# A change to a kernel

A Trainium2 kernel in Tile. Each change is traced through the code before it is run; then its result is given, and at the end why.

## The inputs

From the reference program:

~~~python
kernel_name = 'mk_prb_d1_jaxref_r8_84e0dd'
~~~

The reference program's inputs, by name, type and shape:

~~~text
L0_attn_x: float32 [4, 512, 256]
L0_attn_Wq: float32 [256, 256]
L0_attn_Wk: float32 [64, 256]
L0_attn_Wv: float32 [64, 256]
L0_attn_Wp: float32 [256, 256]
L0_ffn_gate_w: float32 [16, 256]
L0_ffn_w_gate_up: float32 [16, 256, 352]
L0_ffn_w_down: float32 [16, 176, 256]
L0_ffn_shared_gate_up: float32 [256, 704]
L0_ffn_shared_down: float32 [352, 256]
~~~

## The kernel

This version passes the check below. Parts that the changes do not touch are left out, as marked.

~~~python
import heapq
from contextlib import ExitStack
import numpy as np
import concourse.bass as bass
import concourse.tile as tile
from concourse import mybir
from concourse._compat import with_exitstack
from concourse.bass_types import dram_disjoint_views
from concourse.masks import make_identity
F32 = mybir.dt.float32
I32 = mybir.dt.int32
BF16 = mybir.dt.bfloat16
AF = mybir.ActivationFunctionType
ALU = mybir.AluOpType
AX = mybir.AxisListType
P = 128
B, T, H = 4, 512, 256
NT = T // P
NTT = B * NT
NH = H // P
G, C, D = 4, 4, 16
SLOT = 32
# ... lines 23 to 38 stand in the diff
MASKED = -1e30
WHOLE = 1.5 * 2**23
class Plan:
    ENGINES = ("PE", "DVE", "ACT", "POOL", "SP")
# ... lines 43 to 49 stand in the diff
        self.ops = {}
        self.rooms = {pool: list(range(n)) for pool, n in rooms.items()}
        self.at = {}
    def op(
        self, key, engine, cost, run, after=(), takes=(), gives=(), wait=0.0, dense=0.0, form="",
    ):
        assert key not in self.ops, key
        self.ops[key] = dict(
            key=key, engine=engine, cost=cost, run=run, after=sorted(set(after), key=str),
            takes=list(takes), gives=list(gives), wait=wait, dense=dense, form=form,
        )
    def starts(self, turns, users):
        ops, after_turn, start = self.ops, {}, {}
        for i, k in enumerate(turns):
            after_turn[k] = start[k] = i * self.TURN
        left = {k: len(o["after"]) for k, o in ops.items()}
        line = [k for k in ops if left[k] == 0]
        for k in line:
            for u in users.get(k, ()):
                left[u] -= 1
                if left[u] == 0:
# ... lines 71 to 73 left out
        for k in reversed(line):
            o = ops[k]
            if k not in start:
                end = after_turn[k] + self.LAST + o["cost"] + o["wait"]
                end = min([end, *(start[u] for u in users.get(k, ()))])
                start[k] = end - o["cost"] - o["wait"] - self.LATENCY[o["engine"]]
        return start
    def order(self, turns):
        ops = self.ops
        left, users, readers = {}, {}, {}
# ... lines 84 to 92 left out
        free = {pool: dict.fromkeys(n, 0.0) for pool, n in self.rooms.items()}
        ready = {e: [] for e in self.ENGINES}
# ... lines 95 to 99 left out
        done, turn = [], 0
        fast, window, dense_in, form = False, 0, 0.0, ""
# ... lines 102 to 106 left out
        while events:
            now = events[0][0]
            while events and events[0][0] <= now + 1e-9:
                _, _, kind, k = heapq.heappop(events)
# ... lines 111 to 117 left out
            for e in self.ENGINES:
# ... lines 119 to 136 left out
                if e == "PE":
# ... lines 138 to 141 left out
                    form = o["form"]
                    dense_in += o["dense"]
                    turn += 1
# ... lines 145 to 149 left out
                seen = end + self.LATENCY[e] + o["wait"]
                for u in users.get(k, ()):
                    left[u] -= 1
                    at = end if ops[u]["engine"] == e and not o["wait"] else seen
                    seen_at[u] = max(seen_at[u], at)
                    if left[u] == 0:
                        n += 1
                        heapq.heappush(events, (seen_at[u], n, "ready", u))
                for name in o["gives"]:
                    readers[name] -= 1
                    if readers[name] == 0:
                        n += 1
                        heapq.heappush(events, (seen, n, "free", name))
        assert len(done) == len(ops), (turns[turn:], free)
        return done
def turns_of(text):
    keys = (word.split(".") for word in text.split())
    return [(name, *map(int, numbers)) for name, *numbers in keys]
TURNS = turns_of("""
# ... lines 169 to 200 stand in the diff
    dram = ctx.enter_context(tc.tile_pool(name="dram", bufs=1, space=bass.MemoryType.DRAM))
    psum = ctx.enter_context(tc.tile_pool(name="psum", bufs=1, space=bass.MemoryType.PSUM))
    def sbuf(name, shape, dtype=F32):
        return const.tile([P, *shape], dtype, name=name)
    banks = [psum.tile([P, T], F32, name=f"bank_{i}") for i in range(8)]
# ... lines 206 to 212 stand in the diff
    plan = Plan({"bank": 8} | {k: n for k, (n, _) in shapes.items()})
    def bank(*name):
        return banks[plan.at["bank", *name]]
    def buf(pool, *name):
        return bufs[pool][plan.at[(pool, *name)]]
# ... lines 218 to 224 stand in the diff
    x_d = dram.tile([NB + B * T, H], F32, name="x_d")
    y_d = dram.tile([NB + TOPK * B * T, H], F32, name="y_d")
    y_of = dram_disjoint_views(y_d, NB)
    ident, not_after, ones = sbuf("ident", [P]), sbuf("not_after", [P], BF16), sbuf("ones", [P], BF16)
    mask = sbuf("mask", [T])
    minus_half = sbuf("minus_half", [NT])
    passing = sbuf("passing", [2 * HEADS * D])
    junks = [sbuf("junk", [T]), passing[:, :T]]
    junk, turns_of_junk = junks[0], iter(range(B * NT * G * C))
    straight = passing[:, : HEADS * D].rearrange("p (h d) -> p h d", d=D)
    crossed = passing[:, HEADS * D :].rearrange("p (h d) -> p h d", d=D)
    picks = bufs["yt"][0].rearrange("p k (t e) -> p k t e", e=E)
    going_on = bufs["yt"][1][:, 0, :]
    work = bufs["yt"][1][:, 1, :].rearrange("p (t e) -> p t e", e=E)
    others = bufs["yt"][2][:, 0, :].rearrange("p (t e) -> p t e", e=E)
    both, until = (bufs["xr"][m].bitcast(BF16)[:, : NTT * E] for m in range(2))
    going_on = going_on.bitcast(BF16)[:, : NTT * E]
    turned_logits = [bufs["ys"][b][:, :P] for b in range(B)]
    tops, places_of = sbuf("tops", [TOPK, NTT]), sbuf("places_of", [TOPK, NTT])
    exps, end = sbuf("exps", [NTT, E + 1]), sbuf("end", [2, E])
    share = sbuf("share", [TOPK, NTT])
    row_of, block_of = sbuf("row_of", [TOPK, NTT], BF16), sbuf("block_of", [TOPK, NTT], BF16)
    behind_halves, owner = sbuf("behind_halves", [1]), sbuf("owner", [1], I32)
# ... lines 248 to 275 stand in the diff
    def counted(name, shape, pattern, base=0, step=0, dtype=F32):
        whole = sbuf(f"{name}_i", shape, I32)
        nc.gpsimd.iota(whole, pattern=pattern, base=base, channel_multiplier=step)
        t = sbuf(name, shape, dtype)
        nc.gpsimd.tensor_copy(t, whole)
        counts[name] = t
    def pads_of_heads(of):
        for t in of:
            nc.gpsimd.memset(t, 0.0)
            nc.gpsimd.memset(t[:, C * G :, D : D + 1], 1.0)
# ... lines 286 to 291 stand in the diff
            nc.gpsimd.memset(t[:, :, :, D : D + 1], 0.5)
    def masks():
        nc.gpsimd.memset(mask, 0.0)
        nc.gpsimd.affine_select(
            out=mask[:, T - P :],
            in_=mask[:, T - P :],
            compare_op=ALU.is_ge,
            fill=MASKED,
# ... lines 300 to 317 left out
    def numbers():
# ... lines 319 to 323 left out
        counted("behind", [1], [[1, 1]], base=NB, step=1)
    def scratch(name, b, shape, dtype=F32):
        if (name, b) not in small:
            small[name, b] = sbuf(f"{name}_{b}", shape, dtype)
        return small[name, b]
    def moments(b, t):
        mv = scratch("mv", b, [NT, 2])
        st = scratch("st", t % 2, [6])
        nc.vector.bn_stats(st, xn[b][:, t, :])
        nc.vector.bn_aggr(mv[:, t, :], st)
    def variances(b, t):
        nc.vector.tensor_scalar(
            scratch("rstd", b, [NT])[:, t], scratch("mv", b, [NT, 2])[:, t, 1], EPS, None, ALU.add
        )
    def roots(b, t):
        rstd = scratch("rstd", b, [NT])[:, t]
        nc.gpsimd.tensor_tensor(rstd, rstd, minus_half[:, t], ALU.pow)
    def shifts(b, t):
        nc.vector.scalar_tensor_tensor(
            out=scratch("shift", b, [NT])[:, t],
            in0=scratch("mv", b, [NT, 2])[:, t, 0],
            scalar=-1.0,
            in1=scratch("rstd", b, [NT])[:, t],
            op0=ALU.mult,
            op1=ALU.mult,
# ... lines 349 to 355 stand in the diff
            nc.gpsimd.tensor_scalar(x_t, x_t, rstd, shift, ALU.mult, ALU.add)
    def norm_stored(b):
        nc.sync.dma_start(
            out=x_d[NB + b * T : NB + (b + 1) * T].rearrange("(t p) h -> p t h", p=P), in_=xn[b]
        )
    def nothing_stored():
        for rows_d in (x_d, y_d):
            nc.sync.dma_start(
                out=rows_d[:NB], in_=bufs["qk"][-1][:NB, :8, :].rearrange("p g s -> p (g s)")
# ... lines 365 to 367 left out
    def norm_turned(b, m):
        of = tiles_of(b, m)
        tp = bank("xnT", b, m)[:, : NH * len(of) * P].rearrange("p (c t) -> p c t", c=NH)
        for i, t in enumerate(of):
            for c in range(NH):
                nc.tensor.transpose(
                    tp[:, c, i * P : (i + 1) * P], xn[b][:, t, c * P : (c + 1) * P], ident
                )
    def norm_kept(b, m):
        of = tiles_of(b, m)
        nc.scalar.copy(
            xnT[:, :, b * T + of[0] * P : b * T + (of[-1] + 1) * P],
            bank("xnT", b, m)[:, : NH * len(of) * P].rearrange("p (c t) -> p c t", c=NH),
# ... lines 381 to 399 left out
    def choose(m):
        tiles = slice(m * NTT // 2, (m + 1) * NTT // 2)
        logits = bank("lg", m)[:, : 2 * P].rearrange("p (n s) -> p n s", s=SLOT)[:, :, :E]
        scored, rest = work[:, tiles], others[:, tiles]
        def wide(a):
# ... lines 405 to 464 left out
    def rows_of_choices():
        rank = bank("rank")
        total = rank[:, NTT * E : (NTT + 1) * E]
        over, taken, odd, first, onward = (
# ... lines 469 to 507 left out
    def owners():
# ... lines 509 to 519 left out
    def hot_rows(k):
        flat = buf("pr", "marks", k).rearrange("p g q -> p (g q)").bitcast(BF16)
        return flat[:, : NTT * P].rearrange("p (t r) -> p t r", r=P)
    def hot_blocks(k):
        flat = buf("pr", "marks", k).rearrange("p g q -> p (g q)").bitcast(BF16)
        flat, n = flat[:, NTT * P :], NTT * NB
# ... lines 526 to 535 left out
    def blocks_marked(k):
        marked, plain = hot_blocks(k)
        size = [P, NTT, NB]
# ... lines 539 to 562 left out
        nc.vector.tensor_copy(goals, bank("table")[:, NB : 2 * NB])
        nc.vector.tensor_tensor(goals, goals, bank("table")[:, :NB], ALU.add)
# ... lines 565 to 568 left out
        nc.vector.tensor_tensor(goals, goals, counts["blocks"], ALU.max)
# ... lines 570 to 580 left out
    def rotate(n):
        half, t = D // 2, n % NT
# ... lines 583 to 593 left out
        nc.vector.tensor_tensor(buf("qk", n)[:, :, :D], straight, crossed, ALU.add)
# ... lines 595 to 597 left out
    def q_turned(n):
        tq, qk = bank("qT", n), buf("qk", n)
# ... lines 600 to 607 left out
    def k_turned(n):
        qk = buf("qk", n)
# ... lines 610 to 615 left out
    def scores(n, first):
        w, qT, kT = (n % NT + 1) * P, buf("qT", n), buf("kT", n // NT)
        for c in range(first, first + SCORED[n % NT]):
            at = slice((c - first) * w, (c - first + 1) * w)
            for g in range(G):
                rows = slice(g * SLOT, g * SLOT + D)
# ... lines 622 to 624 left out
    def maximum(n, c, g):
        i = n % NT
        w, first = (i + 1) * P, c - c % SCORED[i]
# ... lines 628 to 637 left out
    def maxima_turned(n):
        for m in range(NT):
            rows = slice(m * SLOT, (m + 1) * SLOT)
# ... lines 641 to 643 left out
    def scores_turned(n, j):
        qT, kT = buf("qT", n), buf("kT", n // NT)
        for g in range(G):
            rows = slice(g * SLOT, g * SLOT + D + 1)
# ... lines 648 to 677 left out
    def normalise(n):
        at = buf("avs", n).rearrange("p (r x s) -> p r x s", r=C // NH, s=SLOT)
# ... lines 680 to 713 left out
    def shared_parts(b, k):
# ... lines 715 to 717 left out
        if k == SK - 1:
            rest = bank("s64", b)
            return hs[:SR, k, :], rest[:SR], rest[SR : 2 * SR]
        at = b % 2 * 2 * SQ
        ends = bank("s32", b // 2)
        return hs[SR : SR + SQ, SK - 1, :], ends[at : at + SQ], ends[at + SQ : at + 2 * SQ]
    def shared_tanh(b, k):
        hs, gate, _ = shared_parts(b, k)
        nc.scalar.activation(hs, gate, AF.Tanh, scale=0.5)
    def shared_gate(b, k):
        hs, gate, _ = shared_parts(b, k)
        nc.vector.scalar_tensor_tensor(
            out=hs, in0=hs, scalar=1.0, in1=gate, op0=ALU.add, op1=ALU.mult
        )
    def shared_up(b, k):
        hs, _, up_of = shared_parts(b, k)
        nc.vector.tensor_tensor(hs, hs, up_of, ALU.mult)
    def shared_silu(b, k):
        hs, gate, _ = shared_parts(b, k)
        nc.scalar.activation(hs, gate, AF.Silu)
    def up_kept(b, k):
        nc.scalar.copy(buf("pr", "up", b)[:, k, :], bank("su", b, k))
    def doubled(b, k):
        hs, _, up_of = shared_parts(b, k)
        nc.vector.scalar_tensor_tensor(
            out=hs,
            in0=hs,
            scalar=2.0,
            in1=up_of if k >= SK - 1 else buf("pr", "up", b)[:, k, :],
            op0=ALU.mult,
            op1=ALU.mult,
        )
# ... lines 750 to 756 stand in the diff
            m = min(P, SI - k * P)
            nc.tensor.matmul(
                o,
                buf("hs", n // NT)[:m, k, tokens(n)],
                w_sd_sb[:m, k, :],
                start=(k == 0),
                stop=False,
            )
        for k in range(NH):
            nc.tensor.matmul(
                o, buf("attnT", n)[:, k * P : (k + 1) * P], w_p_sb[:, k, :], start=False, stop=(k == NH - 1)
            )
    def place_of(n):
        return xn[n // NT][:, n % NT, :]
    def add_input(n, base):
        nc.vector.scalar_tensor_tensor(
            out=place_of(n), in0=bank("o", n)[:, :H], scalar=0.5, in1=base, op0=ALU.mult, op1=ALU.add
        )
    def results_in(n):
        nc.sync.dma_start(
            out=buf("yt", n),
            in_=y_d[NB:].rearrange("(k t p) h -> t p k h", k=TOPK, p=P)[n],
        )
    def results_added(n, other):
        for k in range(TOPK):
            nc.vector.scalar_tensor_tensor(
                out=other,
                in0=buf("yt", n)[:, k, :],
                scalar=share[:, k, n : n + 1],
                in1=other,
                op0=ALU.mult,
                op1=ALU.add,
            )
    def written(n):
# ... lines 791 to 835 stand in the diff
        h, gu = inner(k), bank("gu", k)
        nc.vector.scalar_tensor_tensor(
            out=h, in0=h, scalar=1.0, in1=gu[:, :I], op0=ALU.add, op1=ALU.mult
# ... lines 839 to 881 stand in the diff
        nc.gpsimd.indirect_dma_start(
            out=y_of[k],
            out_offset=bass.IndirectOffsetOnAxis(ap=goal[:, k : k + 1], axis=0),
            in_=buf("ys", "y", k),
            in_offset=None,
        )
    WARM = 4
    ASIDE = (0, 1, 2)
# ... lines 890 to 896 stand in the diff
        ("pads_of_heads", 2.2, lambda: pads_of_heads(bufs["qk"][:3])),
        ("last_pads_of_heads", 0.75, lambda: pads_of_heads(bufs["qk"][3:])),
        ("pads_of_values", 1.3, pads_of_values), ("pads_of_maxima", 0.5, pads_of_maxima),
        ("masks", 1.5, masks), ("places", 0.4, lambda: counted("places", [E], [[1, E]])),
        ("for_ranks", 1.9, for_ranks), ("numbers", 2.0, numbers),
    )):
        op((key,), "POOL", cost, run, after=[("root", 0, NT - 1)] * (m > 0))
    op(("nothing",), "SP", 1.0, nothing_stored, after=[("last_pads_of_heads",)], wait=2.0)
    op(("begun",), "SP", 0.0, lambda: None, wait=1.8)
    for m in range(WARM):
        op(
            ("warm", m), "PE", 0.86, warmed, m, dense=0.8,
# ... lines 909 to 921 stand in the diff
            of = range(NT)[ts]
            t = of[0]
            op(
# ... lines 925 to 936 stand in the diff
                ("xnT", b, m), "PE", 0.22 * len(tiles_of(b, m)), norm_turned, b, m, dense=0.2,
                after=[("norm", b, t) for t in tiles_of(b, m)], takes=[("bank", "xnT", b, m)],
            )
            op(
                ("xnTs", b, m), "ACT", 0.26 if b == 0 else 0.48, norm_kept, b, m,
                after=[("xnT", b, m)], gives=[("bank", "xnT", b, m)],
            )
        op(
            ("stored", b), "SP", 0.5, norm_stored, b, wait=3.6,
            after=[("norm", b, t) for t in range(NT)],
        )
        op(
            ("lgT", b), "PE", 0.45, logits_turned, b, form="cols32", dense=0.4,
            after=[*turned[b], ("w_in",)],
            takes=[("bank", "lgT", b)],
# ... lines 952 to 956 left out
    for m in range(2):
        op(
            ("lg", m), "PE", 0.22, logits, m, dense=0.2,
            after=[("lgTs", 2 * m + b) for b in range(2)], takes=[("bank", "lg", m)],
# ... lines 961 to 969 left out
    op(
        ("rank",), "PE", 0.35, ranks, dense=0.3, after=[("until",)],
        takes=[("bank", "rank")],
# ... lines 973 to 978 left out
    for k in range(TOPK):
        op(
            ("at", k), "DVE", 1.9, blocks_marked, k,
            after=[("rows",), ("numbers",)], takes=[("pr", "marks", k)],
        )
        op(
            ("hot", k), "DVE", 2.2, rows_marked, k, after=[("at", k)],
        )
        op(
            ("enter", k), "PE", 1.1, entered, k, dense=0.5,
            after=[("hot", k)] + [("enter", 0)] * k,
            takes=[("bank", "table")] * (k == 0), gives=[("pr", "marks", k)],
        )
    op(
        ("table",), "DVE", 1.3, table_kept, after=[("enter", TOPK - 1)],
        gives=[("bank", "table")],
    )
    blocks_done = [("res", k) for k in range(NB)]
    for n in range(NTT):
        b, i = n // NT, n % NT
        mine = turned[b]
        op(
            ("proj", n), "PE", 1.285, project, n, dense=1.28,
            after=[turned[b][i if b == 0 else i // 2], ("w_in",)], takes=[("bank", "proj", n)],
# ... lines 1003 to 1013 stand in the diff
            ("kT", n), "PE", 0.11, k_turned, n, dense=0.1,
            after=[("rot", n)], takes=[("bank", "kT", n)], gives=[("qk", n)],
        )
        op(
            ("kTs", n), "ACT", 0.155, k_kept, n, gives=[("bank", "kT", n)],
            after=[("kT", n)] + [("kTs", b * NT)] * (i > 0), takes=[("kT", b)] * (i == 0),
        )
        op(
            ("qT", n), "PE", 0.435, q_turned, n, dense=0.43, after=[("rot", n)],
            takes=[("bank", "qT", n), ("qT", n), ("mx", n)], gives=[("qk", n)],
        )
        op(
            ("qTs", n), "ACT", 0.48, q_kept, n,
            after=[("qT", n)], gives=[("bank", "qT", n)],
# ... lines 1028 to 1030 left out
        for c in range(0, C, together):
            op(
                ("sc", n, c), "PE", (0.225, 0.435, 0.65, 0.86)[i] * together, scores, n, c,
                form="rows32", dense=0.1 * (i + 1) * together, after=[("qTs", n), *keys],
                takes=[("bank", "sc", n, c, g) for g in range(G)], gives=[("qT", n), ("kT", b)],
# ... lines 1036 to 1043 left out
        op(
            ("mxT", n), "DVE", 0.87, maxima_turned, n, after=found,
            takes=[("mxT", n)], gives=[("mx", n)],
        )
        op(
            ("placed", n), "ACT", 0.5, maxima_placed, n,
            after=[("mxT", n)], gives=[("mxT", n)], wait=5.0,
        )
        for q, j in enumerate([i, *range(i)]):
            op(
                ("st", n, j), "PE", 0.86, scores_turned, n, j, form="rows32", dense=0.45,
                after=[("placed", n), *keys],
                takes=[("bank", "st", n, j, g) for g in range(G)] + [("pr", n, j)],
# ... lines 1057 to 1072 left out
        for q, j in enumerate([*range(i), i]):
            op(
# ... lines 1075 to 1077 left out
                takes=[("bank", "av", n)] * (q == 0), gives=[("pr", n, j), ("v", b)],
            )
            last = ("sum", n, j)
        op(
            ("avs", n), "DVE", 0.74, sums_turned, n, after=[last],
            takes=[("avs", n)], gives=[("bank", "av", n)],
        )
        op(
            ("attn", n), "DVE", 0.75, normalise, n, after=[("avs", n)],
            takes=[("attn", n)], gives=[("avs", n)],
        )
        op(
            ("attnT", n), "DVE", 0.4, attn_turned, n, after=[("attn", n)],
            takes=[("attnT", n)], gives=[("attn", n)],
        )
        op(
            ("o", n), "PE", 2.16, project_back, n, dense=2.0,
            after=[("attnT", n)] + [("su*", b, k) for k in range(SK + 1)],
            takes=[("bank", "o", n)], gives=[("attnT", n), ("hs", b)],
        )
        late = n in LATE
        op(
            ("xr", n), "SP", 0.5, input_again, n, wait=2.3, takes=[("xr", n)],
            after=[("attn", n)] if not late else [("yt", n)],
        )
        op(
            ("yt", n), "SP", 0.5, results_in, n, wait=3.5,
# ... lines 1105 to 1107 left out
        if not late:
# ... lines 1109 to 1116 left out
            op(("out", n), "SP", 0.5, written, n, after=[("fin", n)], wait=2.5)
        else:
# ... lines 1119 to 1126 left out
            op(("out", n), "SP", 0.5, written, n, after=[("in", n)], wait=2.5)
    for b in range(B):
        mine = turned[b]
        ends = ("s32", b // 2)
        if b % 2:
            op(
# ... lines 1133 to 1135 left out
                takes=[("bank", *ends)] + [("hs", b)] * (b > 1),
            )
        for k in range(SK + 1):
# ... lines 1139 to 1147 left out
            else:
                op(
                    gate, "PE", 1.72, shared_half, "sg", b, k, dense=1.7,
                    after=[*mine, ("w_sg",)] + [ends] * (b > 2),
                    takes=[("bank", *gate)] + [("hs", b)] * (k == 0 and b < 3),
                )
                op(
                    up_of, "PE", 1.72, shared_half, "su", b, k, dense=1.7,
                    after=[*mine, ("w_su",), gate] + [("suk", b, 0)] * (k > 0 and b in ASIDE),
                    takes=[("bank", *up_of)],
# ... lines 1158 to 1160 left out
            if b in ASIDE:
# ... lines 1162 to 1167 left out
                else:
                    op(
                        ("sgt", b, k), "ACT", 0.49, shared_tanh, b, k, after=[*started, ("exps",)],
                    )
                    op(
                        ("sg*", b, k), "DVE", 0.6, shared_gate, b, k, after=[("sgt", b, k)],
                    )
                if apart:
                    op(
                        ("suk", b, k), "ACT", 0.48, up_kept, b, k, after=[up_of],
                        takes=[("pr", "up", b)] * (k == 0), gives=[("bank", *up_of)],
                    )
                op(
                    ("su*", b, k), "DVE", 0.6, doubled if early else shared_up, b, k,
                    after=[("suk", b, k) if apart else up_of, ("silu" if early else "sg*", b, k)],
                    gives=[("pr", "up", b) if apart else ("bank", *up_of)],
                )
                continue
            op(
                ("sgt", b, k), "ACT", 0.49, shared_tanh, b, k, after=[*started, ("exps",)],
            )
            op(
                ("sg*", b, k), "DVE", 0.75, shared_gate, b, k, after=[("sgt", b, k)],
                gives=[("bank", *gate)],
            )
            op(
# ... lines 1194 to 1254 stand in the diff
    ):
        setup()
        for o in run:
            o["run"]()
def _rotation():
    half = D // 2
    inv = (np.float32(1.0) / np.float32(10000.0) ** (np.arange(half, dtype=np.float32) / np.float32(half)))
    ang = np.arange(T, dtype=np.float32)[:, None] * inv.astype(np.float32)[None, :]
    c, s = np.cos(ang), np.sin(ang)
    return np.concatenate([c, c], 1).astype(np.float32), np.concatenate([-s, s], 1).astype(np.float32)
def kernel(**inputs):
    import concourse.bacc as bacc
    from concourse.bass_utils import run_bass_kernel_spmd
    a = {k.removeprefix("L0_"): np.asarray(v) for k, v in inputs.items()}
    wq = a["attn_Wq"].reshape(G, C, D, H).transpose(3, 1, 0, 2).reshape(H, G * C * D)
# ... lines 1270 to 1299 stand in the diff
    args = [
        nc.dram_tensor(k, v.shape, mybir.dt.from_np(v.dtype), kind="ExternalInput").ap()
        for k, v in arrays.items()
    ]
    out = nc.dram_tensor("out", (B, T, H), F32, kind="ExternalOutput").ap()
    with tile.TileContext(nc) as tc:
        tile_attn_moe_block(tc, *args, out)
    r = run_bass_kernel_spmd(nc, [arrays], core_ids=[0])
    return r.results[0]["out"]
~~~

## The check

Each version is built for the chip and then run in the instruction-level simulator with its race detector on. The run must end, and the outputs must be finite and agree with the reference within bounds. A version can fail by a data race, a semaphore race, a deadlock, NaN or inf, wrong values, a read of memory that it has not written, or a refusal by the build. The simulator fills memory that was never written with NaN and refuses most reads of bytes that still belong to an earlier tile. Tile gives a tile its slot at its first write; tiles of one tag take their slots in the order in which the code first writes them, while other ready work may be reordered; a deadlock over slots is found when the kernel is built. The race detector takes semaphore waits and drains, with what follows from them, as order. Queue order serves between TensorE's matmuls and transposes, except in the row-tile case below; on another engine it does not order a compute instruction's write after an earlier compute instruction's read, whatever the distance. It also counts as data races, when nothing orders them, two engines on one PSUM bank and 32-partition quadrant, reads included; two matmuls from different row tiles of one tiling mode into one bank and quadrant; and two Pool instructions in which different Q7 cores both read or both write the same 16 partitions, the cores being counted from each operand's start partition. A wait on an engine's compute instruction covers its earlier compute instructions. Most reads of SBUF or PSUM bytes last written under another tensor's name are refused, padding included.

## Change 1, to the kernel above

~~~diff
--- before.py
+++ after.py
@@ -23,16 +23,16 @@
 HEADS = G * C + G
 NQK = HEADS * D
 NV = G * D
-E, TOPK, I, IR = 16, 2, 176, 64
-IM = I - IR
+E, TOPK, I = 16, 2, 176
 SI = 2 * I
 SK = -(-SI // P)
 SM = SI // P * P
 SR = (SI - SM) * 2 // 3
 SQ = SI - SM - SR
 NPROJ = NQK + NV + SLOT
-WE = NH * SI + 2 * H
 R, Q = P // 2, P // 4
+NR, NI = H // R, -(-I // R)
+WE = NR * SI + NI * H
 NHALF = B * T * TOPK // R
 NB = NHALF // 2 + E * Q // P
 EPS = 1e-5
@@ -43,7 +43,7 @@
     LATENCY = {"PE": 0.2, "DVE": 0.12, "ACT": 0.19, "POOL": 0.12, "SP": 0.1}
     SPAN, DENSE, WAKE = 3.4, 1.25, 0.06
     CHANGE = {
-        "": 0.17, "rows32": 0.21, "cols64": 0.16, "cols32": 0.14, "rows64": 0.16, "rows64_cols32": 0.14
+        "": 0.16, "rows32": 0.21, "cols64": 0.16, "cols32": 0.14, "rows64": 0.16, "rows64_cols32": 0.14
     }
     TURN, LAST = 0.85, 1000.0
     def __init__(self, rooms):
@@ -169,32 +169,28 @@
 warm.0 warm.1 xnT.0.0 warm.2 xnT.0.1 xnT.0.3 proj.0 xnT.0.2 proj.3 proj.2 xnT.1.1 lgT.0 xnT.1.0
 proj.1 sg.1.0 lgT.1 xnT.2.0 qT.3 kT.0 qT.0 lg.0 xnT.3.0 xnT.2.1 warm.3 kT.3 xnT.3.1 sc.0.0 lgT.2
 lgT.3 lg.1 sg.1.1 qT.2 sg.2.0 su.2.0 kT.2 kT.1 rank sg.0.0 sg.0.1 sg.2.1 su.2.1 s64.1 su.0.0 su.1.0
-s64.0 enter.0 enter.1 su.1.1 su.0.1 sc.2.1 s32.0 sc.2.0 s64.2 xsT.0 proj.4 xsT.1 gu.0 gu.1 sc.2.3
-xsT.3 xsT.2 hT.0 gu.2 y.0 z.0 sc.2.2 st.0.0 gu.3 sc.3.1 xsT.5 kT.4 qT.1 hT.1 xsT.4 sc.1.0 y.1 z.1
-proj.6 st.2.2 sc.1.2 gu.4 gu.5 st.2.1 proj.5 sc.3.2 xsT.6 xsT.7 hT.2 gu.6 y.2 z.2 sc.3.0 st.2.0 gu.7
-sc.3.3 xsT.9 kT.6 hT.3 qT.5 xsT.8 sum.2.0 sum.2.1 sum.2.2 sum.0.0 st.1.0 y.3 gu.8 gu.9 z.3 st.1.1
-hT.4 xsT.10 o.2 kT.5 xsT.11 qT.4 sc.5.2 st.3.1 sum.1.0 sum.1.1 st.3.0 sc.4.0 gu.10 y.4 gu.11 z.4
-st.3.3 hT.5 proj.7 y.5 z.5 st.3.2 sc.5.0 proj.8 xsT.13 kT.7 proj.10 qT.6 xsT.12 sum.3.0 sum.3.1
-sum.3.2 sc.6.3 gu.12 gu.13 sum.3.3 xsT.14 xsT.15 hT.6 sc.6.2 y.6 z.6 sc.6.1 st.5.1 gu.14 gu.15
-st.4.0 xsT.17 xsT.16 proj.9 hT.7 qT.7 sc.6.0 y.7 z.7 st.5.0 sc.7.2 gu.16 gu.17 sc.7.0 xsT.19 o.0
-kT.8 kT.10 xsT.18 hT.8 sc.7.3 y.8 gu.18 gu.19 z.8 st.6.2 sum.5.0 sum.5.1 st.6.0 sc.7.1 hT.9 qT.9
-xsT.20 kT.9 sum.4.0 st.6.1 y.9 gu.20 z.9 sc.9.0 qT.10 xsT.21 sum.6.0 sc.9.2 sum.6.1 sum.6.2 st.7.3
-gu.21 xsT.22 st.7.2 o.5 xsT.23 hT.10 sc.10.1 st.7.0 gu.22 y.10 gu.23 z.10 sc.10.0 st.7.1 sum.7.0
-xsT.24 hT.11 proj.12 st.9.1 sum.7.1 sum.7.2 sum.7.3 sc.10.2 y.11 gu.24 z.11 sc.10.3 qT.8 xsT.25 o.3
-xsT.26 proj.11 st.9.0 sc.8.0 gu.25 proj.14 kT.11 qT.11 xsT.27 kT.12 hT.12 proj.15 kT.14 gu.26 gu.27
-y.12 z.12 sc.11.3 st.10.0 proj.13 hT.13 xsT.28 xsT.29 sc.11.2 st.10.1 sum.9.0 sum.9.1 y.13 gu.28
-z.13 sc.11.1 st.10.2 gu.29 sc.11.0 kT.13 qT.15 hT.14 xsT.31 xsT.32 o.1 y.14 z.14 kT.15 st.8.0
-sc.15.2 sum.10.0 gu.32 sc.15.1 xsT.30 qT.14 hT.16 sum.10.1 sum.10.2 y.16 z.16 sc.14.3 st.11.3 gu.30
-gu.31 sc.15.3 xsT.34 xsT.33 o.4 hT.15 sc.15.0 st.11.0 s32.1 y.15 z.15 sc.14.0 gu.33 o.7 hT.17
-st.11.1 sum.8.0 y.17 z.17 sc.14.1 st.11.2 sum.11.0 sum.11.1 st.15.3 sum.11.2 sum.11.3 st.15.1
-st.15.0 o.6 xsT.35 st.15.2 gu.34 gu.35 sc.14.2 hT.18 hT.19 qT.13 qT.12 y.19 sc.13.0 z.19 y.18 z.18
-sc.12.0 sg.3.0 o.8 sc.13.2 su.3.0 o.9 s64.3 o.10 o.11 sg.3.1 su.3.1 sum.15.0 sum.15.1 st.13.0
-sum.15.2 st.13.1 sum.15.3 st.14.2 st.12.0 sum.13.0 sum.13.1 st.14.0 st.14.1 sum.12.0 o.13 o.12
-sum.14.0 sum.14.1 sum.14.2 o.15 o.14
+s64.0 enter.0 enter.1 su.1.1 su.0.1 sc.2.1 s32.0 sc.2.0 s64.2 proj.4 xsT.0 gu.0 sc.2.3 xsT.1 hT.0
+y.0 sc.2.2 st.0.0 gu.1 sc.3.1 kT.4 qT.1 hT.1 xsT.2 sc.1.0 y.1 proj.6 st.2.2 sc.1.2 gu.2 st.2.1
+proj.5 sc.3.2 xsT.3 hT.2 y.2 sc.3.0 st.2.0 gu.3 sc.3.3 kT.6 hT.3 qT.5 xsT.4 sum.2.0 sum.2.1 sum.2.2
+sum.0.0 st.1.0 y.3 gu.4 st.1.1 hT.4 o.2 kT.5 xsT.5 qT.4 sc.5.2 st.3.1 sum.1.0 sum.1.1 st.3.0 sc.4.0
+y.4 gu.5 st.3.3 hT.5 proj.7 y.5 st.3.2 sc.5.0 proj.8 kT.7 proj.10 qT.6 xsT.6 sum.3.0 sum.3.1 sum.3.2
+sc.6.3 gu.6 sum.3.3 xsT.7 hT.6 sc.6.2 y.6 sc.6.1 st.5.1 gu.7 st.4.0 xsT.8 proj.9 hT.7 qT.7 sc.6.0
+y.7 st.5.0 sc.7.2 gu.8 sc.7.0 o.0 kT.8 kT.10 xsT.9 hT.8 sc.7.3 y.8 gu.9 st.6.2 sum.5.0 sum.5.1
+st.6.0 sc.7.1 hT.9 qT.9 kT.9 sum.4.0 st.6.1 y.9 sc.9.0 qT.10 xsT.10 sum.6.0 sc.9.2 sum.6.1 sum.6.2
+st.7.3 gu.10 st.7.2 o.5 xsT.11 hT.10 sc.10.1 st.7.0 y.10 gu.11 sc.10.0 st.7.1 sum.7.0 hT.11 proj.12
+st.9.1 sum.7.1 sum.7.2 sum.7.3 sc.10.2 y.11 sc.10.3 qT.8 xsT.12 o.3 proj.11 st.9.0 sc.8.0 gu.12
+proj.14 kT.11 qT.11 xsT.13 kT.12 hT.12 proj.15 kT.14 gu.13 y.12 sc.11.3 st.10.0 proj.13 hT.13 xsT.14
+sc.11.2 st.10.1 sum.9.0 sum.9.1 y.13 sc.11.1 st.10.2 gu.14 sc.11.0 kT.13 qT.15 hT.14 o.1 y.14 kT.15
+st.8.0 sc.15.2 sum.10.0 sc.15.1 xsT.15 qT.14 sum.10.1 sum.10.2 sc.14.3 st.11.3 gu.15 sc.15.3 xsT.16
+o.4 hT.15 sc.15.0 st.11.0 s32.1 y.15 sc.14.0 gu.16 o.7 hT.16 st.11.1 sum.8.0 y.16 sc.14.1 st.11.2
+sum.11.0 sum.11.1 st.15.3 sum.11.2 sum.11.3 st.15.1 st.15.0 o.6 xsT.17 st.15.2 gu.17 sc.14.2 hT.17
+qT.13 qT.12 sc.13.0 y.17 sc.12.0 sg.3.0 o.8 sc.13.2 su.3.0 o.9 s64.3 o.10 o.11 sg.3.1 su.3.1
+sum.15.0 sum.15.1 st.13.0 sum.15.2 st.13.1 sum.15.3 st.14.2 st.12.0 sum.13.0 sum.13.1 st.14.0
+st.14.1 sum.12.0 o.13 o.12 sum.14.0 sum.14.1 sum.14.2 o.15 o.14
 """)
 @with_exitstack
 def tile_attn_moe_block(
-    ctx: ExitStack, tc: tile.TileContext, x, w_in, w_p, w_e, w_sh, w_sd, cos, sin, out
+    ctx: ExitStack, tc: tile.TileContext, x, w_in, w_p, w_e, w_sh, w_sd, turn, out
 ):
     nc = tc.nc
     const = ctx.enter_context(tc.tile_pool(name="const", bufs=1))
@@ -206,7 +202,7 @@
     shapes = dict(
         pr=(4, [G, T]), qk=(4, [HEADS, SLOT]), qT=(3, [C, P]), kT=(2, [T]), v=(2, [NT, G, SLOT]),
         mx=(3, [SLOT]), mxT=(1, [P]), avs=(1, [T]), attn=(2, [H]), attnT=(3, [H]), hs=(3, [SK, T]), xr=(3, [H]),
-        xs=(5, [H]), we=(8, [WE]), xsT=(2, [NH, P]), h=(2, [2, I]), hT=(2, [3, P]), ys=(4, [H]),
+        xs=(3, [2, H]), we=(4, [WE]), xsT=(2, [NR, P]), h=(2, [2, NI * R]), hT=(2, [NI, P]), ys=(4, [H]),
         yt=(4, [TOPK, H]),
     )
     bufs = {k: [sbuf(f"{k}_{i}", s) for i in range(n)] for k, (n, s) in shapes.items()}
@@ -218,7 +214,8 @@
     xn = [sbuf(f"xn_{b}", [NT, H]) for b in range(B)]
     xnT = sbuf("xnT", [NH, B * T])
     w_in_sb = sbuf("w_in_sb", [NH, NPROJ])
-    cos_sb, sin_sb = sbuf("cos_sb", [NT, D]), sbuf("sin_sb", [NT, D])
+    rotation = sbuf("rotation", [2, NT, D])
+    cos_sb, sin_sb = rotation[:, 0], rotation[:, 1]
     w_sh_sb = sbuf("w_sh_sb", [NH, 2 * SI])
     w_sd_sb = sbuf("w_sd_sb", [SK, H])
     w_p_sb = sbuf("w_p_sb", [NH, H])
@@ -248,28 +245,25 @@
     goal, token = sbuf("goal", [NB], I32), sbuf("token", [NB], I32)
     counts, small = {}, {"loaded": sbuf("loaded", [NT])}
     def shared_in(cols):
-        nc.sync.dma_start(
-            out=w_sh_sb[:, :, cols], in_=w_sh.rearrange("(c p) n -> p c n", p=P)[:, :, cols]
-        )
+        nc.sync.dma_start(out=w_sh_sb[:, :, cols], in_=w_sh[:, :, cols])
     def setup():
         nc.gpsimd.memset(minus_half, -0.5)
         nc.scalar.activation(small["loaded"], minus_half, AF.Silu)
         nc.vector.memset(junk, 1.0)
-        for t in range(NT):
-            queue = (nc.sync, nc.scalar)[t % 2]
-            queue.dma_start(out=xn[0][:, t, :], in_=x[0, t * P : (t + 1) * P])
-        nc.sync.dma_start(out=xn[1], in_=x[1].rearrange("(t p) h -> p t h", p=P))
-        nc.scalar.dma_start(out=w_in_sb, in_=w_in.rearrange("(c p) n -> p c n", p=P))
+        for queue, ts in ((nc.sync, slice(0, 2)), (nc.scalar, slice(2, NT))):
+            queue.dma_start(out=xn[0][:, ts, :], in_=x[0, :, ts, :])
+        for queue, c in ((nc.sync, 0), (nc.scalar, 1)):
+            queue.dma_start(out=w_in_sb[:, c, :], in_=w_in[:, c, :])
+        nc.sync.dma_start(out=xn[1], in_=x[1])
+        nc.scalar.dma_start(out=rotation, in_=turn)
         shared_in(slice(0, SM))
-        nc.scalar.dma_start(out=cos_sb, in_=cos.rearrange("(t p) d -> p t d", p=P))
-        nc.scalar.dma_start(out=sin_sb, in_=sin.rearrange("(t p) d -> p t d", p=P))
         for b in range(2, B):
-            nc.sync.dma_start(out=xn[b], in_=x[b].rearrange("(t p) h -> p t h", p=P))
+            nc.sync.dma_start(out=xn[b], in_=x[b])
         shared_in(slice(SM, 2 * SI))
         for k in range(SK):
             m = min(P, SI - k * P)
             nc.sync.dma_start(out=w_sd_sb[:m, k, :], in_=w_sd[k * P : k * P + m, :])
-        nc.sync.dma_start(out=w_p_sb, in_=w_p.rearrange("c p n -> p c n"))
+        nc.sync.dma_start(out=w_p_sb, in_=w_p)
         make_identity(nc, ident)
     def warmed(m):
         nc.tensor.matmul(bank("warm"), ident, junk, start=True, stop=True)
@@ -286,6 +280,8 @@
     def pads_of_maxima():
         for t in bufs["mx"]:
             nc.gpsimd.memset(t, 0.0)
+        for t in bufs["h"]:
+            nc.gpsimd.memset(t[:, :, I:], 0.0)
     def pads_of_values():
         for t in bufs["v"]:
             nc.gpsimd.memset(t, 0.0)
@@ -349,7 +345,12 @@
         )
     def norm(b, t):
         x_t, at = xn[b][:, t, :], slice(t, t + 1)
-        rstd, shift = (scratch(name, b, [NT])[:, at] for name in ("rstd", "shift"))
+        rstd = scratch("rstd", b, [NT])[:, at]
+        if norm_engine(b, t) == "DVE":
+            mean = scratch("mv", b, [NT, 2])[:, at, 0]
+            nc.vector.tensor_scalar(x_t, x_t, mean, rstd, ALU.subtract, ALU.mult)
+            return
+        shift = scratch("shift", b, [NT])[:, at]
         if norm_engine(b, t) == "ACT":
             nc.scalar.activation(x_t, x_t, AF.Identity, bias=shift, scale=rstd)
         else:
@@ -750,7 +751,7 @@
     def tokens(n):
         return slice(n % NT * P, (n % NT + 1) * P)
     def input_again(n):
-        nc.sync.dma_start(out=buf("xr", n), in_=x[n // NT, tokens(n), :])
+        nc.sync.dma_start(out=buf("xr", n), in_=x[n // NT, :, n % NT, :])
     def project_back(n):
         o = bank("o", n)[:, :H]
         for k in range(SK):
@@ -791,45 +792,47 @@
         nc.sync.dma_start(out=out[n // NT, tokens(n), :], in_=place_of(n))
     def rows_in(k):
         nc.gpsimd.indirect_dma_start(
-            out=buf("xs", k),
+            out=buf("xs", k // 2)[:, k % 2, :],
             out_offset=None,
             in_=x_d,
             in_offset=bass.IndirectOffsetOnAxis(ap=token[:, k : k + 1], axis=0),
         )
-    def parts(k):
-        return (2, R, 2 * k) if k < NHALF // 2 else (4, Q, NHALF + 4 * (k - NHALF // 2))
-    def weights_in(k, m):
-        at = parts(k)[2] + m
+    def parts(p):
+        return (2, R) if p < NHALF // 4 else (4, Q)
+    def side(i):
+        return slice(i * R, (i + 1) * R)
+    def weights_in(p, m, i):
+        n, k = parts(p)[0], 2 * p + i
+        at = n * k - (0 if n == 2 else NHALF) + m
         e = nc.sync.value_load(owner[at : at + 1, 0:1], min_val=0, max_val=E - 1)
         nc.sync.dma_start(
-            out=buf("we", k, m), in_=w_e[k % 2 if k < NHALF // 2 else 0][bass.ds(e, 1)].rearrange("o p n -> (o p) n")
-        )
-    def rows_turned(k):
-        for c in range(NH):
+            out=buf("we", p, m)[side(i)], in_=w_e[bass.ds(e, 1)].rearrange("o p n -> (o p) n")
+        )
+    def rows_turned(p):
+        for c in range(NR):
             nc.tensor.transpose(
-                bank("xsT", k)[:, c * P : (c + 1) * P], buf("xs", k)[:, c * P : (c + 1) * P], ident
-            )
-    def rows_kept(k):
-        nc.scalar.copy(buf("xsT", k).rearrange("p c t -> p (c t)"), bank("xsT", k)[:, :H])
-    def up(k):
-        n, size, _ = parts(k)
-        for c in range(NH):
+                bank("xsT", p)[:, c * P : (c + 1) * P], buf("xs", p)[:, :, c * R : (c + 1) * R], ident
+            )
+    def rows_kept(p):
+        nc.scalar.copy(buf("xsT", p).rearrange("p c t -> p (c t)"), bank("xsT", p))
+    def pass_of(p, name, left, first, width, size, start, stop):
+        n, wide = parts(p)
+        for i in range(2):
+            of = slice(i * R, i * R + size)
             for m in range(n):
-                rows = slice(m * size, (m + 1) * size)
+                rows = slice(m * wide, (m + 1) * wide)
                 nc.tensor.matmul(
-                    bank("gu", k)[rows, :SI],
-                    buf("xsT", k)[:, c, rows],
-                    buf("we", k, m)[:, c * SI : (c + 1) * SI],
-                    start=(c == 0),
-                    stop=(c == NH - 1),
+                    bank(name, 2 * p + i)[rows, :width],
+                    left[of, rows],
+                    buf("we", p, m)[of, first : first + width],
+                    start=start,
+                    stop=stop,
                 )
-    def group(k):
-        return k // 2 if k < NHALF // 2 else k - NHALF // 4
-    def blocks_of(p):
-        first = 2 * p if p < NHALF // 4 else p + NHALF // 4
-        return list(enumerate(range(first, first + (2 if p < NHALF // 4 else 1))))
+    def up(p):
+        for c in range(NR):
+            pass_of(p, "gu", buf("xsT", p)[:, c, :], c * SI, SI, R, c == 0, c == NR - 1)
     def inner(k):
-        return buf("h", group(k))[:, k % 2 if k < NHALF // 2 else 0, :]
+        return buf("h", k // 2)[:, k % 2, :I]
     def up_tanh(k):
         nc.scalar.activation(inner(k), bank("gu", k)[:, :I], AF.Tanh, scale=0.5)
     def up_gate(k):
@@ -839,43 +842,16 @@
         )
         nc.vector.tensor_tensor(h, h, gu[:, I:SI], ALU.mult)
     def inner_turned(p):
-        h, hT = buf("h", p), bank("hT", p)
-        n = len(blocks_of(p))
-        h = h.rearrange("p m i -> p (m i)")
-        for m in range(n):
-            cols = slice(m * (I + IR), m * (I + IR) + IM)
-            nc.tensor.transpose(hT[:IM, (m + 1) * P : (m + 2) * P], h[:, cols], ident)
-        nc.tensor.transpose(hT[: n * IR, :P], h[:, IM : IM + n * IR], ident)
+        for c in range(NI):
+            nc.tensor.transpose(
+                bank("hT", p)[:, c * P : (c + 1) * P], buf("h", p)[:, :, c * R : (c + 1) * R], ident
+            )
     def inner_kept(p):
-        n = len(blocks_of(p))
-        flat = buf("hT", p).rearrange("p c t -> p (c t)")
-        for rows, cols in ((n * IR, slice(0, P)), (IM, slice(P, (n + 1) * P))):
-            nc.scalar.copy(flat[:rows, cols], bank("hT", p)[:rows, cols])
+        nc.scalar.copy(buf("hT", p).rearrange("p c t -> p (c t)"), bank("hT", p)[:, : NI * P])
     def down(p):
-        for i, k in blocks_of(p):
-            n, size, _ = parts(k)
-            for m in range(n):
-                rows = slice(m * size, (m + 1) * size)
-                nc.tensor.matmul(
-                    bank("y", k)[rows, :H],
-                    buf("hT", p)[:IM, 1 + i, rows],
-                    buf("we", k, m)[:IM, NH * SI : NH * SI + H],
-                    start=True,
-                    stop=False,
-                )
-    def down_rest(p):
-        for i, k in blocks_of(p):
-            n, size, _ = parts(k)
-            of = slice(i * IR, (i + 1) * IR)
-            for m in range(n):
-                rows = slice(m * size, (m + 1) * size)
-                nc.tensor.matmul(
-                    bank("y", k)[rows, :H],
-                    buf("hT", p)[of, 0, rows],
-                    buf("we", k, m)[of, NH * SI + H :],
-                    start=False,
-                    stop=True,
-                )
+        for c in range(NI):
+            size = min(R, I - c * R)
+            pass_of(p, "y", buf("hT", p)[:, c, :], NR * SI + c * H, H, size, c == 0, c == NI - 1)
     def results_kept(k):
         nc.scalar.copy(buf("ys", "y", k), bank("y", k)[:, :H])
     def results_out(k):
@@ -890,7 +866,7 @@
     LATE = (12, 13, 14)
     SCORED = [T // ((i + 1) * P) for i in range(NT)]
     def norm_engine(b, t):
-        return "POOL" if b > 0 and t % 2 else "ACT"
+        return "DVE" if b == 0 else "POOL" if t % 2 else "ACT"
     def op(key, engine, cost, run, *args, **more):
         plan.op(key, engine, cost, lambda: run(*args), **more)
     for m, (key, cost, run) in enumerate((
@@ -909,13 +885,13 @@
             after=[("begun",)] if m == 0 else [("warm", m - 1)],
             takes=[("bank", "warm")] * (m == 0), gives=[("bank", "warm")],
         )
-    ready = {1: 6.3, 2: 9.8, 3: 11.8}
+    ready = {1: 7.0, 2: 9.6, 3: 11.3}
     turned = {b: [("xnTs", b, m) for m in range(NT if b == 0 else 2)] for b in range(B)}
-    for name, at in (("w_in", 7.0), ("w_sg", 7.8), ("w_su", 13.2)):
+    for name, at in (("w_in", 5.8), ("turn", 6.5), ("w_sg", 8.0), ("w_su", 12.5)):
         op((name,), "SP", 0.0, lambda: None, wait=at)
     for b in range(B):
         for t in range(NT) if b == 0 else (0,):
-            op(("x", b, t), "SP", 0.0, lambda: None, wait=ready[b] if b else (3.2, 3.2, 3.9, 3.9)[t])
+            op(("x", b, t), "SP", 0.0, lambda: None, wait=ready[b] if b else (3.3, 3.3, 4.0, 4.0)[t])
         for t in range(NT):
             op(("mv", b, t), "DVE", 0.6, moments, b, t, after=[("x", b, t if b == 0 else 0)])
         for ts in [slice(t, t + 1) for t in range(NT)] if b == 0 else [slice(0, NT)]:
@@ -925,12 +901,13 @@
                 ("var", b, t), "DVE", 0.1, variances, b, ts, after=[("mv", b, t) for t in of]
             )
             op(("root", b, t), "POOL", 0.6, roots, b, ts, after=[("var", b, t)])
-            op(("shift", b, t), "DVE", 0.1, shifts, b, ts, after=[("root", b, t)])
+            if b > 0:
+                op(("shift", b, t), "DVE", 0.1, shifts, b, ts, after=[("root", b, t)])
             for u in of:
                 e = norm_engine(b, u)
                 op(
-                    ("norm", b, u), e, {"ACT": 0.5, "POOL": 0.54}[e], norm, b, u,
-                    after=[("shift", b, t)],
+                    ("norm", b, u), e, {"ACT": 0.5, "POOL": 0.54, "DVE": 0.33}[e], norm, b, u,
+                    after=[("shift" if b else "root", b, t)],
                 )
         for m in range(len(turned[b])):
             op(
@@ -1003,11 +980,11 @@
         )
         op(
             ("rot", n), "DVE", 1.5, rotate, n,
-            after=[("proj", n), ("pads_of_heads",), ("last_pads_of_heads",)], takes=[("qk", n)], gives=[("bank", "proj", n)],
+            after=[("proj", n), ("turn",), ("pads_of_heads",), ("last_pads_of_heads",)], takes=[("qk", n)], gives=[("bank", "proj", n)],
         )
         op(
             ("v", n), "ACT", 0.11, values_kept, n,
-                after=[("proj", n), ("pads_of_values",)] + [("v", b * NT)] * (i > 0),
+                after=[("rot", n), ("pads_of_values",)] + [("v", b * NT)] * (i > 0),
             takes=[("v", b)] * (i == 0), gives=[("bank", "proj", n)],
         )
         op(
@@ -1194,61 +1171,64 @@
                 ("su*", b, k), "DVE", 0.75, shared_up, b, k,
                 after=[up_of, ("sg*", b, k)], gives=[("bank", *up_of)],
             )
-    for k in range(NB):
-        p, first, blocks = group(k), k == blocks_of(group(k))[0][1], [k for _, k in blocks_of(group(k))]
-        form, rest = {2: ("cols64", "rows64"), 4: ("cols32", "rows64_cols32")}[parts(k)[0]]
-        loads = [("we", k, m) for m in range(parts(k)[0])]
-        for m, key in enumerate(loads):
-            op(
-                key, "SP", 1.5, weights_in, k, m, wait=5.0, after=[("owners",)], takes=[key],
-            )
-        op(
-            ("get", k), "POOL", 1.3, rows_in, k, wait=4.8,
-            after=[("table",)] + [("stored", b) for b in range(B)], takes=[("xs", k)],
-        )
-        op(
-            ("xsT", k), "PE", 0.22, rows_turned, k, dense=0.21, after=[("get", k)],
-            takes=[("bank", "xsT", k), ("xsT", k)], gives=[("xs", k)],
-        )
-        op(
-            ("xsTs", k), "ACT", 0.26, rows_kept, k, after=[("xsT", k)],
-            gives=[("bank", "xsT", k)],
-        )
-        op(
-            ("gu", k), "PE", 1.19, up, k, form=form, dense=1.17,
-            after=[("xsTs", k), *loads] + [("gu", k - 1)] * (not first),
-            takes=[("bank", "gu", k)] + [("h", p)] * first, gives=[("xsT", k)],
-        )
-        op(
-            ("gut", k), "ACT", 0.21, up_tanh, k, after=[("gu", k), ("exps",)],
-        )
-        op(("gu*", k), "DVE", 0.65, up_gate, k, after=[("gut", k)], gives=[("bank", "gu", k)])
-        if first:
-            op(
-                ("hT", p), "PE", 0.11 * (len(blocks) + 1), inner_turned, p, dense=0.1 * (len(blocks) + 1),
-                after=[("gu*", m) for m in blocks],
-                takes=[("bank", "hT", p), ("hT", p)], gives=[("h", p)],
-            )
-            op(
-                ("hTs", p), "ACT", 0.42, inner_kept, p, after=[("hT", p)],
-                gives=[("bank", "hT", p)],
-            )
-            op(
-                ("y", p), "PE", 0.435 * len(blocks), down, p, form=form, dense=0.38 * len(blocks), after=[("hTs", p)],
-                takes=[(pool, "y", m) for pool in ("bank", "ys") for m in blocks],
-            )
-            op(
-                ("z", p), "PE", 0.44, down_rest, p, form=rest, dense=0.25, after=[("y", p)],
-                gives=[("hT", p)] + [("we", m, i) for m in blocks for i in range(len(loads))],
-            )
-        op(
-            ("ys", k), "ACT", 0.26, results_kept, k, after=[("z", p)],
-            gives=[("bank", "y", k)],
-        )
-        op(
-            ("res", k), "POOL", 1.3, results_out, k, after=[("ys", k)], wait=6.5,
-            gives=[("ys", "y", k)],
-        )
+    for p in range(NB // 2):
+        blocks = range(2 * p, 2 * p + 2)
+        form = {R: "rows64", Q: "rows64_cols32"}[parts(p)[1]]
+        loads = [("we", p, m) for m in range(parts(p)[0])]
+        for key in loads:
+            for i in range(2):
+                op(
+                    (*key, i), "SP", 1.5, weights_in, p, key[-1], i, wait=5.0,
+                    after=[("owners",)] + [(*key, 0)] * i, takes=[key] * (i == 0),
+                )
+        for k in blocks:
+            op(
+                ("get", k), "POOL", 1.3, rows_in, k, wait=4.8,
+                after=[("table",)] + [("stored", b) for b in range(B)] + [("get", 2 * p)] * (k % 2),
+                takes=[("xs", p)] * (k % 2 == 0),
+            )
+        op(
+            ("xsT", p), "PE", 0.44, rows_turned, p, dense=0.42, after=[("get", k) for k in blocks],
+            takes=[("bank", "xsT", p), ("xsT", p)], gives=[("xs", p)],
+        )
+        op(
+            ("xsTs", p), "ACT", 0.48, rows_kept, p, after=[("xsT", p)],
+            gives=[("bank", "xsT", p)],
+        )
+        op(
+            ("gu", p), "PE", 2.38, up, p, form=form, dense=2.34,
+            after=[("xsTs", p)] + [(*key, i) for key in loads for i in range(2)],
+            takes=[("bank", "gu", k) for k in blocks] + [("h", p)], gives=[("xsT", p)],
+        )
+        for k in blocks:
+            op(
+                ("gut", k), "ACT", 0.21, up_tanh, k, after=[("gu", p), ("exps",), ("pads_of_maxima",)],
+            )
+            op(
+                ("gu*", k), "DVE", 0.65, up_gate, k, after=[("gut", k)], gives=[("bank", "gu", k)],
+            )
+        op(
+            ("hT", p), "PE", 0.33, inner_turned, p, dense=0.3, after=[("gu*", k) for k in blocks],
+            takes=[("bank", "hT", p), ("hT", p)], gives=[("h", p)],
+        )
+        op(
+            ("hTs", p), "ACT", 0.37, inner_kept, p, after=[("hT", p)],
+            gives=[("bank", "hT", p)],
+        )
+        op(
+            ("y", p), "PE", 1.29, down, p, form=form, dense=1.0, after=[("hTs", p)],
+            takes=[(pool, "y", k) for pool in ("bank", "ys") for k in blocks],
+            gives=[("hT", p), *loads],
+        )
+        for k in blocks:
+            op(
+                ("ys", k), "ACT", 0.26, results_kept, k, after=[("y", p)],
+                gives=[("bank", "y", k)],
+            )
+            op(
+                ("res", k), "POOL", 1.3, results_out, k, after=[("ys", k)], wait=6.5,
+                gives=[("ys", "y", k)],
+            )
     run = plan.order(TURNS)
     with tc.manual_schedule(
         engines={getattr(mybir.EngineType, e) for e in ("PE", "DVE", "Activation", "Pool", "SP")}
@@ -1270,30 +1250,29 @@
     filler = np.zeros((H, SLOT - E), np.float32)
     w_in = np.concatenate([wq, a["attn_Wk"].T, a["attn_Wv"].T, a["ffn_gate_w"].T, filler], axis=1)
     w_p = a["attn_Wp"].reshape(H, G, C // NH, NH, D).transpose(3, 1, 2, 4, 0).reshape(NH, P, H)
-    gate_up = a["ffn_w_gate_up"].reshape(E, NH, P, SI).transpose(0, 2, 1, 3).reshape(E, P, NH * SI)
-    down = a["ffn_w_down"]
-    def panels(first, rest):
-        blank = [np.zeros((E, P, H), np.float32) for _ in range(2)]
-        blank[0][:, :IM] = down[:, first : first + IM]
-        blank[1][:, rest[0] : rest[0] + IR] = down[:, rest[1] : rest[1] + IR]
-        return np.concatenate([gate_up, *blank], axis=2)
-    cos, sin = _rotation()
+    gate_up = a["ffn_w_gate_up"].reshape(E, NR, R, SI).transpose(0, 2, 1, 3).reshape(E, R, NR * SI)
+    down = np.zeros((E, NI * R, H), np.float32)
+    down[:, :I] = a["ffn_w_down"]
+    down = down.reshape(E, NI, R, H).transpose(0, 2, 1, 3).reshape(E, R, NI * H)
+    def by_rows(w):
+        return w.reshape(-1, P, w.shape[-1]).transpose(1, 0, 2)
     arrays = {
-        "x": a["attn_x"],
-        "w_in": w_in,
-        "w_p": w_p,
-        "w_e": np.stack([panels(0, (0, IM)), panels(IR, (IR, 0))]),
-        "w_sh": np.concatenate(
-            [
-                a["ffn_shared_gate_up"][:, half * SI + lo : half * SI + hi]
-                for lo, hi in ((0, SM), (SM, SM + SR), (SM + SR, SI))
-                for half in range(2)
-            ],
-            axis=1,
+        "x": a["attn_x"].reshape(B, NT, P, H).transpose(0, 2, 1, 3),
+        "w_in": by_rows(w_in),
+        "w_p": w_p.transpose(1, 0, 2),
+        "w_e": np.concatenate([gate_up, down], axis=2),
+        "w_sh": by_rows(
+            np.concatenate(
+                [
+                    a["ffn_shared_gate_up"][:, half * SI + lo : half * SI + hi]
+                    for lo, hi in ((0, SM), (SM, SM + SR), (SM + SR, SI))
+                    for half in range(2)
+                ],
+                axis=1,
+            )
         ),
         "w_sd": a["ffn_shared_down"],
-        "cos": cos,
-        "sin": sin,
+        "turn": np.stack([w.reshape(NT, P, D).transpose(1, 0, 2) for w in _rotation()], axis=1),
     }
     arrays = {f"in_{k}": np.ascontiguousarray(v) for k, v in arrays.items()}
     nc = bacc.Bacc("TRN2", target_bir_lowering=False, num_devices=1)
~~~

### Trace

1. Hunks, in order.
   - Constants: `IM` and `IR` go; `NR, NI = H // R, -(-I // R)` and a new `WE` come.
   - `CHANGE` and `TURNS`: planner cost; expert turns are now pairs 0..17 and `z` is gone.
   - Signature: `turn` replaces `cos, sin`.
   - `shapes`: `xs`, `we`, `xsT`, `h`, `hT`. `rotation` replaces two tiles.
   - `setup`: input DMAs in a partition-major layout.
   - `pads_of_maxima`: zeros `h[:, :, I:]`.
   - `norm`: a DVE form for batch 0. `input_again`: new index into `x`.
   - Experts: `rows_in`, `parts`, `weights_in`, `rows_turned`, `pass_of`, `inner_turned`, `down`.
   - Plan ops: `turn`, no `shift` for b = 0, `v` after `rot`, the pair loop.
   - Host arrays.

2. Constants. R=64, Q=32, NR=4, NI=3, SI=352. WE = 4*352 + 3*256 = 2176. NHALF = 64 and NB = 32 + 4 = 36, giving 18 pairs. SBUF change per partition: `xs` 5120 to 6144, `we` 38912 to 34816, `xsT` 2048 to 4096, `h` 2816 to 3072, `hT` unchanged at 3072. The net is -768 bytes, and `rotation` equals the two old tiles, so space closes.

3. Do host layouts match the DMAs? `x` is (B, P, NT, H), so `x[0, :, ts, :]` is [128, 2, 256] against `xn[0][:, ts, :]`; both halves cover tiles 0..3. `x[1]` is [128, 4, 256], equal to `xn[1]`. `by_rows(w_in)` is [128, 2, NPROJ], with row c*128+p at [p, c], as before. `w_p` goes to (P, NH, H). `turn` stacks two [P, NT, D] arrays on axis 1, giving [128, 2, 4, 16], the shape of `rotation`; cosine is index 0 as `_rotation` returns it. `input_again` reads tile `n % NT` at every p, the same tokens. The `arrays` order matches the signature. Closed.

4. DVE norm. `mean` is `mv[:, at, 0]`, shape [P,1]; `rstd` is [P,1]. Both are fp32, so the shared pointer dtype holds. `(x - mean) * rstd` equals the earlier scale and shift. The output covers exactly the input, not a shifted overlap. `rstd` comes from Pool's pow; `mean` comes from `bn_aggr` on the same engine, where the Trainium skill's page on VectorE says DRAIN does not protect a following scalar read. Tile derives the waits from tile accesses, and no critical section surrounds these. The plan orders `norm` after `("root", 0, t)`, which exists for each single-tile slice. For b > 0 it names `("shift", b, 0)`, still created. Closed.

5. Owner indices. For p=0, k=0,1 and m=0,1: `at` = 0,1,2,3. For p=8, k=17: 34, 35. For p=16, k=32: 4*32-64 = 64..67; for p=17, k=35: 76..79. The old formula 64+4*(k-32) gives the same. `w_e[e]` is [64, 2176], and the destination `buf("we", p, m)[side(i)]` is partitions 0:64 or 64:128. Op keys are `("we", p, m, i)`, and `key[-1]` passes m. The room is taken at i=0, and the i=1 load follows it. Both halves are loaded before `gu`, and the room is given once, by `y`.

6. Gather and transpose. `get` 2p writes `xs[:, 0, :]` and 2p+1 writes `xs[:, 1, :]`; only the first takes the room, and the second is after it. The transpose input `[:, :, c*64:(c+1)*64]` is [128, 2, 64], 128 elements per partition. Output row i*64+j holds block i, feature c*64+j. Is the two-dimensional free pattern legal? Partitions come from dim 0, and the later steps stay inside the tensor (256 elements, then 1), which fits the operand form. Whether the builder compares ranks is not printed; counts agree. Four outputs fill 4*128 = 512 fp32, exactly one bank, and `rows_kept` copies 512 to a [4,128] buffer.

7. Up pass. For i=0 the contraction is partitions 0:64 into `bank("gu", 2p)`; for i=1 it is 64:128 into `bank("gu", 2p+1)`. Can two row tiles meet in one bank and quadrant? Both banks are taken together, so they differ, and each keeps one row tile for all four c. The m loop writes rows 0:64, 64:128 for p<16, or four slices of 32 for p=16,17. Each slice covers whole quadrants, so `start` at c=0 for m=1 does not clear the bits of m=0. The Trainium skill's page on PSUM bounds the zero region by bank and written quadrants. Weights at c*352 and features c*64+r match `gate_up`. All 128 rows of both banks are written before ACT and DVE read them.

8. Inner pads. `inner(k)` writes columns 0:176 of side k%2; the transpose at c=2 reads 128:192. Who writes 176:192? `pads_of_maxima` memsets `t[:, :, I:]` in both `bufs["h"]`, under the same tile names, and each `gut` is planned after it. Later pairs write only 0:176, so zeros remain. The outputs fill `bank("hT", p)[:, :384]` on 128 partitions, and `inner_kept` copies precisely those.

9. Down pass. c=0,1 have size 64, c=2 has 176-128 = 48. Contractions start at partition 0 or 64; 48 rows need the 64-row tile, the same row tile as c=0 and 1, so bank `y` 2p+i never sees a second one. Both operands take the same 48 partitions. Weight offset 1408+c*256 ends at 2176. Host `down` row c*64+r matches h column c*64+r. `start` is only at c=0 and `stop` at c=2. The removed `z` had carried the gives of `hT` and `we`; `y` now gives both, and `ys` follows `y`.

10. Does the plan finish? Sequence for pairs: `xsT.0 gu.0 xsT.1 hT.0 y.0 gu.1`, middle `gu.8 xsT.9 hT.8 y.8 gu.9`, last `xsT.17 gu.17 hT.17 y.17`. Every index 0..17 occurs once for xsT, gu, hT and y. `sc`, `st`, `sum`, `proj`, `kT`, `qT` and `o` keep their sets. `we` has 4 rooms; p=16 needs all four, and `y.15` precedes `gu.16`; `y.16` precedes `gu.17`. xs, xsT, h and hT never need a third live pair ahead of a release, and `ys` holds two pairs. Moving `v` behind `rot` only lengthens the hold of a proj bank: both give it, and `rot` needs nothing from `v`. Room selection is in left-out lines, and the bank count over all interleavings cannot be completed from the print.

11. Other reads of changed names: `blocks_done` still lists `("res", k)` for 36 blocks, and each is created in the pair loop. `results_out` still uses `y_of[k]`. The `turn` op is created with the other load markers before `rot` names it. No printed line still uses `group`, `blocks_of`, `IM` or `cos`.

12. Weighing. No fault was found. The riskiest new accesses are the paired row-tile matmuls, closed by `bank(name, 2 * p + i)`, which binds each bank to one row half. Next is the padded transpose of `h`, closed by `nc.gpsimd.memset(t[:, :, I:], 0.0)`. What remains is the three-dimensional transpose operand and the unseen room choice in the planner. The forecast is that the version passes.

Verdict before the run: it passes the check (chance of passing: 86 in 100).

### Result

The version was refused by the build.

~~~text
AssertionError: matmul: the stationary operand (lhsT) lowers to [[512, 128], [256, 2], [1, 64]], which must be a [K, M] pattern with exactly one free dimension (got 3 dims including the partition dim); slice or rearrange lhsT so its free dims merge (the compiler back end: "RHS AP can only have one free dimension")
  line 1285, in kernel: tile_attn_moe_block(tc, *args, out)
  line 1238, in tile_attn_moe_block: o["run"]()
  line 871, in <lambda>: plan.op(key, engine, cost, lambda: run(*args), **more)
  line 813, in rows_turned: nc.tensor.transpose(
~~~

## Why change 1 failed

Another version passed the same check. Against the failing version:

~~~diff
--- before.py
+++ after.py
@@ -809,9 +809,10 @@
             out=buf("we", p, m)[side(i)], in_=w_e[bass.ds(e, 1)].rearrange("o p n -> (o p) n")
         )
     def rows_turned(p):
+        columns = buf("xs", p).rearrange("p b h -> p (b h)").rearrange("p (j c) -> p c j", c=NR)
         for c in range(NR):
             nc.tensor.transpose(
-                bank("xsT", p)[:, c * P : (c + 1) * P], buf("xs", p)[:, :, c * R : (c + 1) * R], ident
+                bank("xsT", p)[:, c * P : (c + 1) * P], columns[:, c, :], ident
             )
     def rows_kept(p):
         nc.scalar.copy(buf("xsT", p).rearrange("p c t -> p (c t)"), bank("xsT", p))
@@ -842,15 +843,16 @@
         )
         nc.vector.tensor_tensor(h, h, gu[:, I:SI], ALU.mult)
     def inner_turned(p):
+        columns = buf("h", p).rearrange("p b i -> p (b i)").rearrange("p (j c) -> p c j", c=NI)
         for c in range(NI):
             nc.tensor.transpose(
-                bank("hT", p)[:, c * P : (c + 1) * P], buf("h", p)[:, :, c * R : (c + 1) * R], ident
+                bank("hT", p)[:, c * P : (c + 1) * P], columns[:, c, :], ident
             )
     def inner_kept(p):
         nc.scalar.copy(buf("hT", p).rearrange("p c t -> p (c t)"), bank("hT", p)[:, : NI * P])
     def down(p):
         for c in range(NI):
-            size = min(R, I - c * R)
+            size = -(-(I - c) // NI)
             pass_of(p, "y", buf("hT", p)[:, c, :], NR * SI + c * H, H, size, c == 0, c == NI - 1)
     def results_kept(k):
         nc.scalar.copy(buf("ys", "y", k), bank("y", k)[:, :H])
@@ -1250,17 +1252,16 @@
     filler = np.zeros((H, SLOT - E), np.float32)
     w_in = np.concatenate([wq, a["attn_Wk"].T, a["attn_Wv"].T, a["ffn_gate_w"].T, filler], axis=1)
     w_p = a["attn_Wp"].reshape(H, G, C // NH, NH, D).transpose(3, 1, 2, 4, 0).reshape(NH, P, H)
-    gate_up = a["ffn_w_gate_up"].reshape(E, NR, R, SI).transpose(0, 2, 1, 3).reshape(E, R, NR * SI)
+    gate_up = a["ffn_w_gate_up"].reshape(E, R, NR * SI)
     down = np.zeros((E, NI * R, H), np.float32)
     down[:, :I] = a["ffn_w_down"]
-    down = down.reshape(E, NI, R, H).transpose(0, 2, 1, 3).reshape(E, R, NI * H)
     def by_rows(w):
         return w.reshape(-1, P, w.shape[-1]).transpose(1, 0, 2)
     arrays = {
         "x": a["attn_x"].reshape(B, NT, P, H).transpose(0, 2, 1, 3),
         "w_in": by_rows(w_in),
         "w_p": w_p.transpose(1, 0, 2),
-        "w_e": np.concatenate([gate_up, down], axis=2),
+        "w_e": np.concatenate([gate_up, down.reshape(E, R, NI * H)], axis=2),
         "w_sh": by_rows(
             np.concatenate(
                 [
~~~

In `rows_turned` the data handed to `nc.tensor.transpose` is `buf("xs", p)[:, :, c * R : (c + 1) * R]`. The transpose is `in.T @ identity`, so this data is the stationary operand. The tile is [128, 2, 256], which gives [[512, 128], [256, 2], [1, 64]]. The two free dimensions merge only if the outer step, 256, equals 64 * 1, and it does not. The deciding rule comes from the message: lhsT must have exactly one free dimension. The build stops in `rows_turned`.

`inner_turned` holds the same form over h: [[384, 128], [192, 2], [1, 64]]. It was not run.

The repair takes every fourth column of the flattened 512 (step 4, count 128) and every third of 384 (step 3, count 128). Each is one free dimension, and j below 64 is still block 0. Row j of piece c now holds feature 4j + c, or 3j + c for h. `gate_up` as `reshape(E, R, NR * SI)` and `down.reshape(E, R, NI * H)` put the weights in the same order. `size = -(-(I - c) // NI)` gives 59, 59 and 58, together 176. This cures the fault. The old kernel was protected by `buf("xs", k)[:, c * P : (c + 1) * P]` and by flattening h before slicing, each a single run.

On a chip. The build refuses this version, so no program exists and nothing reaches a chip.

The trace in hindsight. Step 6 went wrong. It found the shape [128, 2, 64] and closed with "which fits the operand form", taking the general SBUF form of several `step_elem`/`num_elem` pairs as enough for the stationary side of a matmul. It then left the matter at "counts agree". It wrote the steps, 256 and then 1, but used them only to check that the access stays inside the tensor: 256 against 64 * 1 shows that the dimensions cannot merge. The Trainium skill's page on TensorE gives the role of the operand through `out = in.T @ identity`, and describes the weight read by one step between columns. No printed page states the one-dimension rule itself.

Step 8 checked who writes the pads of h but not the shape of its transpose operand, [128, 2, 64] with step 192, which has the same fault. Step 12 named the three-dimensional operand as a remainder, yet ranked the row-tile matmuls as the riskiest access. The sums of step 2, the owner indices of step 5 and the row-tile banks of steps 7 and 9 recount correctly.

To carry over. When a change makes one transpose or matmul take its stationary operand across two blocks of a tile, write out that operand's [step, count] pairs and check that the free dimensions merge into one. If a strided view is used instead, check that the weight rows and the contraction sizes follow the new order.
